# A change to a kernel

A Trainium2 kernel in raw Bass. Each change is traced through the code before it is run; then its result is given, and at the end why.

## The inputs

The reference program's inputs, by name, type and shape:

~~~text
x: float32 [128, 32, 256]
ctx_1024: float32 [128, 257, 256]
L0_xattn_Wq: float32 [256, 256]
L0_xattn_bq: float32 [256]
L0_xattn_Wk: float32 [256, 256]
L0_xattn_bk: float32 [256]
L0_xattn_Wv: float32 [256, 256]
L0_xattn_bv: float32 [256]
L0_xattn_Wo: float32 [256, 256]
L0_xattn_bo: float32 [256]
L0_attn_q_w: float32 [256, 256]
L0_attn_q_b: float32 [256]
L0_attn_k_w: float32 [256, 256]
L0_attn_k_b: float32 [256]
L0_attn_v_w: float32 [256, 256]
L0_attn_v_b: float32 [256]
L0_attn_o_w: float32 [256, 256]
L0_attn_o_b: float32 [256]
L0_attn_qn_scale: float32 [256]
L0_attn_kn_scale: float32 [256]
L0_ffn_gate_w: float32 [256, 8]
L0_ffn_gate_b: float32 [8]
L0_ffn_w1: float32 [8, 256, 1024]
L0_ffn_b1: float32 [8, 1024]
L0_ffn_w2: float32 [8, 1024, 256]
L0_ffn_b2: float32 [8, 256]
~~~

## The kernel

This version passes the check below. Parts that the changes do not touch are left out, as marked.

~~~python
from contextlib import ExitStack
import numpy as np
import concourse.bass as bass
from concourse import mybir
F32 = mybir.dt.float32
F32R = mybir.dt.float32r
BF16 = mybir.dt.bfloat16
I32 = mybir.dt.int32
ALU = mybir.AluOpType
ACT = mybir.ActivationFunctionType
AX = mybir.AxisListType
P = 128
B, L, D = 128, 32, 256
S = 257
SM = 256
H, HD = 16, 16
C = D // P
TB = P // L
T = B * L // P
HH = H // C
MT = H * L // P
E, CAP, F = 8, 160, 1024
FT = F // P
CR = CAP - P
ROW = 2 * D + 2
SCALE = 1.0 / np.sqrt(HD)
# ... lines 27 to 33 left out
def constants():
# ... lines 35 to 51 left out
    put("token", (E * CAP + p)[:, None])
    put("mhalf", -0.5)
    put("sentinel", 0.0)
# ... lines 55 to 60 stand in the diff
def floor0(count):
    return max(count, 0)
def build(nc, a, out):
    ctx = ExitStack()
    with ctx:
        def sb(name, shape, dt=F32):
            return ctx.enter_context(nc.sbuf_tensor(name, shape, dt))
# ... lines 68 to 72 left out
        wq, wk, wv, wo, av, ao = (sb(n, [P, C, D]) for n in ("wq", "wk", "wv", "wo", "av", "ao"))
        aqk = sb("aqk", [P, C, 2 * D])
        gw = sb("gw", [P, C, E])
        const = sb("const", [P, NCONST])
        wk_p, wv_p, av_p = (sb(n, [P, 2, C, D], F32R) for n in ("wk_p", "wv_p", "av_p"))
        b_qz = sb("b_qz", [P, C, 2])
        aqk_p = sb("aqk_p", [P, 2, C, 2 * D], F32R)
# ... lines 80 to 84 left out
        r_qk = sb("r_qk", [P, 2 * D])
        r_g = sb("r_g", [P, E])
        ctxT = sb("ctxT", [P, 2, C, 2, S])
# ... lines 88 to 97 left out
        att = sb("att", [P, C, P])
        xr, x1, x1b, y1, sq = (sb(n, [P, D]) for n in ("xr", "x1", "x1b", "y1", "sq"))
        y1T_p = sb("y1T_p", [P, 2, C, P], F32R)
        qk, qkc, qks = sb("qk", [P, 2 * D]), sb("qkc", [P, 2 * D]), sb("qks", [P, 2 * D])
        qkT = sb("qkT", [P, 2 * C, P])
        qbd2 = sb("qbd2", [P, C, HH, P])
        v2a = sb("v2a", [P, H, HD + 1])
        th, tabs, sneg = (sb(n, [P, 2 * D]) for n in ("th", "tabs", "sneg"))
        ssum, rsum2 = sb("ssum", [P, H]), sb("rsum2", [P, H])
        att2n, att2 = sb("att2n", [P, D]), sb("att2", [P, C, P])
        row = sb("row", [P, ROW])
        y2T = sb("y2T", [P, C, P])
# ... lines 110 to 113 left out
        msq, mse, rrms = sb("msq", [P, 1]), sb("mse", [P, 1]), sb("rrms", [P, 1])
        logit, lm, nlm, ex, se = (sb(n, [P, w]) for n, w in (("logit", E), ("lm", 1), ("nlm", 1), ("ex", E), ("se", 1)))
        eqr, top, oh = sb("eqr", [P, E]), sb("top", [P, 1]), sb("oh", [P, E], BF16)
# ... lines 117 to 124 stand in the diff
        ffb = sb("ffb", [P, E * (FT + C)])
        b1 = ffb[:, 0:E * FT].rearrange("p (e t) -> p e t", e=E)
        b2 = ffb[:, E * FT:E * (FT + C)].rearrange("p (e c) -> p e c", e=E)
# ... lines 128 to 134 left out
        score = ps("score", [P, MT, 512])
        kps, vps = ps("kps", [P, 2 * SM]), ps("vps", [P, C, D])
        shared = ps("shared", [P, 512])
        gather = ps("gather", [P, C, 2, P])
        sh_c = shared[:, 0:C * P].rearrange("p (c n) -> p c n", c=C)
        spare = score[:, 1, 0:C * P]
# ... lines 141 to 147 stand in the diff
            pt_done pta_evac ptb_evac pv_done ext_step
            xrb_done o1_ps x1_step x1_done x1_pow y1_done sq_done rms_step rrms_done x1b_done y1t_ps
# ... lines 150 to 156 stand in the diff
            settled""".split()
        s = {n: sem(n) for n in names}
        ctx_in = [sem("ctx_in0"), sem("ctx_in1")]
        block = ctx.enter_context(nc.Block())
        def settle(eng):
            eng.sem_inc(s["settled"], 1)
        def load_paired(eng, dst, src, done):
            for n in range(C):
                for e in range(C):
# ... lines 166 to 175 stand in the diff
            return k["sin"].rearrange("p (d o) -> p d o", o=2)[:, :, o].unsqueeze(1).to_broadcast([P, 2 * H, HD // 2])
        def once(t, n=0):
            return t == n
        def norms_ahead(i):
            return i <= T - 3
        @block.sync
        def _(sp):
            def load_ctx(t, r):
                sp.wait_ge(s["ctx_parts"], floor0(TB * (t - 1) + 2 * r + 2))
# ... lines 185 to 218 left out
            def body(i, half):
# ... lines 220 to 239 left out
                if s1:
                    if once(i, 1):
                        sp.wait_ge(s["zeroed"], 1)
                    sp.wait_ge(s["qkT_done"], i)
                    send_diag(lambda h: qkT[HD * h:HD * (h + 1), 0:C, :],
                              lambda h: qbd2[HD * h:HD * (h + 1), :, h, :], "qbd2_in")
                if i <= T - 3:
                    load_ctx(i + 2, 1)
# ... lines 248 to 256 stand in the diff
                sp.dma_start(b_[:, r, :], slots[bass.ds(CAP * e + P, CR), columns]).then_inc(s[f"{done}{r}"], 16)
            for r in range(2):
# ... lines 259 to 261 left out
            for i in range(0, E // 2 - 1):
                for r in range(2):
                    e = 2 * i + r
                    sp.wait_ge(s["dt_ps"], e + 1)
# ... lines 266 to 279 left out
        def _(pe):
            mm = nc.tensor.matmul
# ... lines 282 to 291 left out
                    last = nc.tensor.transpose(sh_c[:, c], xn[:, c * P:(c + 1) * P], k["ident"])
# ... lines 293 to 342 left out
            def transpose_probs(t, j, c):
                pe.wait_ge(s["norm_done"], 2 * (TB * t + j) + c + 1)
                for g in range(2):
                    for n in range(2):
                        at = n * HH * L + g * P
# ... lines 348 to 350 left out
            def weighted_values(t, j):
                b = TB * t + j
                pe.wait_ge(s["v_evac"], b + 1)
                if j == 0:
                    pe.wait_ge(s["ext_step"], floor0(2 * t))
                for c in range(C):
                    pe.wait_ge(s["ptb_evac" if c else "pta_evac"], b + 1)
                    for g in range(4):
                        for n in range(2):
                            last = mm(gather[32 * g:32 * g + 32, c, :, j * L:(j + 1) * L],
                                      vv[:, b_slot(j), n, c * P + 32 * g:c * P + 32 * g + 32],
# ... lines 362 to 371 stand in the diff
                for c in range(C):
                    last = nc.tensor.transpose(to[:, c], x[:, c * P:(c + 1) * P], k["ident"])
                last.then_inc(s[done], 1)
            def project_qk(t):
# ... lines 376 to 383 left out
            def project_v2(t, lo, hi):
                pe.wait_ge(s["y1T_parts"], t + 1)
                steps = [(c, x, y) for c in range(C) for x, y in PASSES]
                for c, x, y in steps[lo:hi]:
                    last = mm(spare, y1T_p[:, x, c, :], av_p[:, y, c, :],
                              start=(c, x) == (0, LO), stop=(c, y) == (C - 1, LO))
                if hi == 6:
                    last.then_inc(s["v2_ps"], 1)
            def transpose_qk(t):
                pe.wait_ge(s["rope_done"], t + 1)
# ... lines 394 to 409 stand in the diff
                        pe.wait_ge(s["zeroed"], 2)
# ... lines 411 to 424 stand in the diff
                pe.wait_ge(s["seen_done"], t + 1)
# ... lines 426 to 435 stand in the diff
            turn("xnT_done", 1)
            transpose_queries(0)
# ... lines 438 to 445 left out
            def body(i, half):
                q, xa, s1, s2 = stages(i)
                t1, t2 = i - 1, i - 2
                t3 = (t2 - 1) if i >= 3 else None
                between = {
                    (0, 1): s2 and (lambda: (turn("relu_done", t2 + 1), scores2(t2))),
# ... lines 452 to 458 stand in the diff
                                     s1 and (spare_free(xa, i, 1), transpose_rows(y1, "y1_done", t1, "y1t_ps", spare_c)),
                                     t3 is not None and (spare_free(xa, i, 1, 1), positions(t3))),
                    (1, 4): s2 and (lambda: self_values(t2, range(11, H))),
# ... lines 462 to 468 stand in the diff
                    (3, 3): s1 and (lambda: (spare_free(xa, i, 3), project_v2(t1, 0, 2))),
                    (3, 4): lambda: (s1 and project_v2(t1, 2, 6), s2 and (turn("logit_done", t2 + 1), gate(t2))),
# ... lines 471 to 474 left out
                for j in range(TB):
# ... lines 476 to 491 left out
                    short(j, 4)
                    if xa:
# ... lines 494 to 505 stand in the diff
            turn("dt_evac", 0)
            def transpose_dispatched(i, r):
# ... lines 508 to 511 left out
                    nc.tensor.transpose(dps[:, c, 0:P], y_a[:, r, c * P:(c + 1) * P], k["ident"])
# ... lines 513 to 521 left out
                    nc.tensor.transpose(kps[:, c * P:(c + 1) * P], eo[:, c, 0:P], k["ident"])
                    last = nc.tensor.transpose(vps[0:CR, 0, c * P:(c + 1) * P], eo[:, c, P:CAP], k["ident"])
# ... lines 524 to 559 left out
        def _(act):
# ... lines 561 to 569 left out
            def copy_rows(dst, src, ready, t, done):
                act.wait_ge(s[ready], t + 1)
                af(dst, src, ACT.Copy).then_inc(s[done], 1)
# ... lines 573 to 592 left out
            def keys(t, r, c):
# ... lines 594 to 596 left out
                af(kT[:, r, c, :, 0:SM], kps[:, :].rearrange("p (j s) -> p j s", j=2), ACT.Identity, bias=b_k[:, c:c + 1],
                   scale=1.0).then_inc(s["k_evac"], 1)
# ... lines 599 to 610 left out
            def probsT(t, j):
                b = TB * t + j
                if j == 2:
                    act.wait_ge(s["pt_done"], 2 * b + 1)
                    af(probT[:, 0, :, :].rearrange("p n x -> p (n x)"), score[:, 0, :], ACT.Copy).then_inc(s["pta_evac"], 1)
                act.wait_ge(s["pt_done"], 2 * b + 2)
                af(probT[:, 1, :, :].rearrange("p n x -> p (n x)"), score[:, 2, :], ACT.Copy).then_inc(s["ptb_evac"], 1)
            def rows_hi(t):
                act.wait_ge(s["y1t_ps"], t + 1)
                act.wait_ge(s["v2_ps"], t)
                af(y1T_p[:, HI], spare_c, ACT.Copy).then_inc(s["y1T_hi"], 1)
            def squares(t):
# ... lines 623 to 633 stand in the diff
            def sigmoid_exp(t):
                act.wait_ge(s["relu_done"], t + 1)
                af(sneg[:, :], sneg[:, :], ACT.Exp, scale=float(-SCALE)).then_inc(s["sneg_exp"], 1)
            def gate_exp(t):
                act.wait_ge(s["logit_done"], t + 1)
                act.wait_ge(s["route_step"], floor0(4 * t))
                af(ex[:, :], logit[:, :], ACT.Exp, bias=nlm[:, 0:1], scale=1.0, accum_out=se[:, 0:1]).then_inc(s["ex_done"], 1)
# ... lines 641 to 658 left out
            def body(i, half):
                q, xa, s1, s2 = stages(i)
                t1, t2 = i - 1, i - 2
                for j in range(TB):
# ... lines 663 to 697 left out
                    if j == 0 and s2:
                        sigmoid_abs(t2)
                    if xa:
# ... lines 701 to 712 stand in the diff
                for f in range(FT):
                    if f % 3 == 0:
                        act.wait_ge(s["h_ps"], 3 * e + f // 3 + 1)
                    af(hid[:, f, :], hps[f // 3][:, f % 3, :], ACT.Gelu_apprx_tanh,
                       bias=b1[:, bass.ds(e, 1), f:f + 1].rearrange("p a b -> p (a b)"), scale=1.0).then_inc(s["hid_done"], 1)
# ... lines 718 to 721 left out
        def _(dve):
# ... lines 723 to 739 left out
            def norm_x(t):
                dve.wait_ge(s["xq_in"], 16 * (t + 1))
                norm_stats(xq[:, :], "q", "xn_stat", 3 * t)
                dve.wait_ge(s["xn_pow"], t)
                v.tensor_scalar(ve["q"][:, :], mv["q"][:, 1:2], 1e-5, None, ALU.add).then_inc(s["xn_stat"], 1)
# ... lines 745 to 778 left out
                v.tensor_copy(probT[:, 0, :, :].rearrange("p n x -> p (n x)"), score[:, 0, :]).then_inc(s["pta_evac"], 1)
# ... lines 780 to 789 left out
                v.scalar_tensor_tensor(att[:, :, :], gather[:, :, 1, :], k["odd"], att[:, :, :], ALU.mult, ALU.add
                                       ).then_inc(s["ext_step"], 1)
# ... lines 792 to 796 left out
            def residual1(t):
                dve.wait_ge(s["o1_ps"], t + 1)
                dve.wait_ge(s["xrb_done"], t + 1)
                dve.wait_ge(s["x1b_done"], t)
                v.tensor_tensor(x1[:, :], shared[:, 0:D], xr[:, :], ALU.add).then_inc(s["x1_step"], 1)
            def residual1_stats(t):
                dve.wait_ge(s["x1_step"], 3 * t + 1)
                v.bn_stats(stat["1"][:, :], x1[:, :]).then_inc(s["x1_step"], 1)
            def residual1_mean(t):
                dve.wait_ge(s["x1_step"], 3 * t + 2)
                settle(dve)
                v.bn_aggr(mv["1"][:, :], stat["1"][:, :]).then_inc(s["x1_step"], 1)
                dve.wait_ge(s["x1_step"], 3 * t + 3)
                v.tensor_scalar(ve["1"][:, :], mv["1"][:, 1:2], 1e-5, None, ALU.add).then_inc(s["x1_done"], 1)
            def norm1(t):
                dve.wait_ge(s["x1_pow"], t + 1)
                v.tensor_scalar(y1[:, :], x1[:, :], mv["1"][:, 0:1], rstd["1"][:, 0:1], ALU.subtract, ALU.mult
                                ).then_inc(s["y1_done"], 1)
            def rows_lo(t):
                dve.wait_ge(s["y1T_hi"], t + 1)
                v.tensor_tensor(y1T_p[:, LO], spare_c, y1T_p[:, HI].bitcast(F32), ALU.subtract).then_inc(s["y1T_parts"], 1)
# ... lines 818 to 829 left out
            def rope_add(t):
                dve.wait_ge(s["qkc_done"], t + 1)
                dve.wait_ge(s["qks_done"], t + 1)
                v.tensor_tensor(qk[:, :], qkc[:, :], qks[:, :], ALU.add).then_inc(s["rope_done"], 1)
            def evac_v2(t):
                dve.wait_ge(s["v2_ps"], t + 1)
                v.tensor_tensor(v2a[:, :, 0:HD], spare.rearrange("p (h d) -> p h d", d=HD),
                                r_v2[:, :].rearrange("p (h d) -> p h d", d=HD), ALU.add).then_inc(s["v2_done"], 1)
            def sigmoid_product(t):
# ... lines 839 to 862 stand in the diff
                dve.wait_ge(s["x2_step"], 3 * t + 2)
                settle(dve)
# ... lines 865 to 878 stand in the diff
            def choose(t):
                dve.wait_ge(s["route_step"], 4 * t + 2)
# ... lines 881 to 891 stand in the diff
                dve.wait_ge(s["cum_ps"], t + 1)
                dve.wait_ge(s["oh_done"], t + 1)
                v.tensor_tensor(cumoh[:, :], counts, oh[:, :], ALU.mult).then_inc(s["cum_read"], 1)
                v.tensor_tensor(seen[:, :], seen[:, :], oh[:, :], ALU.add).then_inc(s["seen_done"], 1)
                dve.wait_ge(s["cum_read"], t + 1)
                v.tensor_reduce(pos[:, :], cumoh[:, :], AX.X, ALU.add).then_inc(s["pos_done"], 1)
            v.memset(qbd2[:], 0.0).then_inc(s["zeroed"], 1)
# ... lines 899 to 925 left out
            def body(i, half):
# ... lines 927 to 994 left out
                if s2:
                    norm2(t2)
# ... lines 997 to 1014 stand in the diff
                dve.wait_ge(s["dt_ps"], e + 1)
                dve.wait_ge(s["h_ps"], floor0(3 * e))
# ... lines 1017 to 1045 left out
        def _(pool):
            g = nc.gpsimd
            def power(n, ready, count, t, done):
                pool.wait_ge(s[ready], count)
                g.tensor_tensor(rstd[n][:, :], ve[n][:, :], k["mhalf"], ALU.pow).then_inc(s[done], 1)
            def residual_bias(t):
                pool.wait_ge(s["xr_in"], 16 * (t + 1))
                g.tensor_tensor(xr[:, :], xr[:, :], r_o[:, :], ALU.add).then_inc(s["xrb_done"], 1)
            def rms(t):
                pool.wait_ge(s["sq_done"], t + 1)
                settle(pool)
                g.tensor_scalar(mse[:, :], msq[:, :], 1e-8, None, ALU.add).then_inc(s["rms_step"], 1)
                pool.wait_ge(s["rms_step"], t + 1)
                g.tensor_tensor(rrms[:, :], mse[:, :], k["mhalf"], ALU.pow).then_inc(s["rrms_done"], 1)
            def residual_bias2(t):
                pool.wait_ge(s["y1_done"], t + 1)
                pool.wait_ge(s["x2_step"], floor0(3 * (t - 1) + 1))
                g.tensor_tensor(x1b[:, :], x1[:, :], r_o2[:, :], ALU.add).then_inc(s["x1b_done"], 1)
# ... lines 1064 to 1092 stand in the diff
                pool.wait_ge(s["route_step"], 4 * (t + 1))
                settle(pool)
# ... lines 1095 to 1101 stand in the diff
                t1, t2 = i - 1, i - 2
                if once(i):
                    power("q", "xn_stat", 6, 1, "xn_pow")
# ... lines 1105 to 1111 left out
                if s2:
                    power("2", "x2_done", t2 + 1, t2, "x2_pow")
                if norms_ahead(i):
# ... lines 1115 to 1123 stand in the diff
                    settle(pool)
                    for rows, res in ((x_a, fa), (x_b, fb)):
                        g.indirect_dma_start(out=out, out_offset=bass.IndirectOffsetOnAxis(
# ... lines 1127 to 1129 left out
def kernel(x, ctx_1024, L0_xattn_Wq, L0_xattn_bq, L0_xattn_Wk, L0_xattn_bk, L0_xattn_Wv, L0_xattn_bv, L0_xattn_Wo,
# ... lines 1131 to 1135 left out
    ctxT = np.asarray(ctx_1024).transpose(2, 0, 1)
# ... lines 1137 to 1154 left out
~~~

## The check

Each version is built for the chip and then run in the instruction-level simulator with its race detector on. The run must end, and the outputs must be finite and agree with the reference within bounds. A version can fail by a data race, a semaphore race, a deadlock, NaN or inf, wrong values, a read of memory that it has not written, or a refusal by the build. The simulator fills memory that was never written with NaN and refuses most reads of bytes that still belong to an earlier tile.

## Change 1, to the kernel above

~~~diff
--- before.py
+++ after.py
@@ -55,6 +55,7 @@
     t[:, CONST["sentinel"][0]] = np.full(P, 1 << 20, np.int32).view(np.float32)
     return t
 PASSES = ((1, 0), (0, 0), (0, 1))
+HOLDS = (8, 3, 0, 5, 2, 4, 2, 3, 24)
 HI, LO = 0, 1
 def paired(x):
     return x.rearrange("p (m e x) -> p e m x", m=4, e=C)
@@ -117,8 +118,7 @@
         seen = sb("seen", [P, E], BF16)
         cumoh, pos = sb("cumoh", [P, E]), sb("pos", [P, 1])
         first, slot, off, kept, slotf = (sb(n, [P, 1]) for n in ("first", "slot", "off", "kept", "slotf"))
-        away, token = sb("away", [P, 1]), sb("token", [P, 1])
-        sloti = sb("sloti", [P, 1], I32)
+        sloti, sloti_a, sloti_z = (sb(n, [P, 1], I32) for n in ("sloti", "sloti_a", "sloti_z"))
         w1 = sb("w1", [P, 2, C, F])
         w2 = sb("w2", [P, 2, FT, D])
         ffb_rows = sb("ffb_rows", [E * (FT + C), P])
@@ -141,7 +141,11 @@
         spare2_c = score[:, 3, 0:C * P].rearrange("p (c n) -> p c n", c=C)
         spare_c = spare.rearrange("p (c n) -> p c n", c=C)
         counts = score[:, 3, C * P:C * P + E]
-        sh_heads = shared[:, 0:H * (HD + 1)].rearrange("p (h d) -> p h d", d=HD + 1)
+        sh_heads, k_heads = (x[:, 0:H * (HD + 1)].rearrange("p (h d) -> p h d", d=HD + 1) for x in (shared, kps))
+        A, Z = T - 2, T - 1
+        half_c = score[:, 2, 0:P]
+        last_c = vps[:, 0, :].rearrange("p (c n) -> p c n", c=C)
+        row_z = ctxT[:, 0, 0].rearrange("p j s -> p (j s)")
         names = """const_in wq_in wkv_in weights_in bf_consts scaled zeroed last_in nlast_done bk_done vlast_done last_ps
             xq_in bq_in xr_in xn_stat xn_pow xn_done qt_ps xnT_done q_ps qT_done bq_done
             k_done k_evac v_done v_evac s_done max_done exp_done rsum_done norm_done
@@ -150,7 +154,7 @@
             qk_ps qk_done qkc_done qks_done rope_done v2_ps v2_done qkt_ps qkT_done qbd2_in s2_ps sig_flat
             pv2_ps ssum_step att2n_done at2_ps att2_done o2_ps x2_step x2_done x2_pow y2_done x2_out
             y2t_ps y2T_done g_ps route_step logit_done ex_done oh_done cum_ps pos_step cum_read seen_done pos_done
-            slot_step slot_done sent slots_init slots_zero away_done top_done
+            slot_step slot_done sent slots_init slots_zero top_done qbd_act qbd_dve sloti_done
             th_done relu_done tabs_done sneg_exp
             y_in0 y_in1 x_in0 x_in1 w1_in0 w1_in1 w2_in0 w2_in1 ffb_in ffb_ps ffb_done wk_in wv_in dt_ps dt_evac h_ps hid_done eo_ps eo_done et_ps fin_done fin_out0 fin_out1
             wparts_hi wparts_done ctx_hi ctx_parts y1T_hi y1T_parts
@@ -166,10 +170,10 @@
                     eng.dma_start(dst[:, n, e * P:(e + 1) * P].rearrange("p (m x) -> p m x", m=4),
                                   paired(src[n * P:(n + 1) * P, :])[:, e]).then_inc(s[done], 16)
         def tiles(body):
-            for i in range(T + 2):
+            for i in range(T):
                 body(i, i % 2)
         def stages(i):
-            return i <= T - 2, i <= T - 1, 1 <= i <= T, 2 <= i
+            return i <= T - 2, i <= T - 1, 1 <= i, 2 <= i
         def pairs(x):
             return x[:, :].rearrange("p (h d o) -> p h d o", d=HD // 2, o=2)
         def sines(o):
@@ -248,9 +252,13 @@
                 if once(i, 2):
                     load_experts()
                 if s2:
-                    sp.wait_ge(s["x2_done"], i - 1)
-                    sp.dma_start(out[bass.ds(P * (i - 2), P), :], row[:, D:2 * D]).then_inc(s["x2_out"], 16)
+                    store_x2(i - 2, row)
+            def store_x2(t, src):
+                sp.wait_ge(s["x2_done"], t + 1)
+                sp.dma_start(out[bass.ds(P * t, P), :], src[:, D:2 * D]).then_inc(s["x2_out"], 16)
             tiles(body)
+            store_x2(A, row)
+            store_x2(Z, row_z)
             sp.wait_ge(s["sent"], 16 * T)
             def load_rows(e, r, a_, b_, columns, done):
                 sp.dma_start(a_[:, r, :], slots[bass.ds(CAP * e, P), columns]).then_inc(s[f"{done}{r}"], 16)
@@ -362,10 +370,10 @@
                                       probT[:, c, n, 2 * L * g:2 * L * (g + 1)].rearrange("p (h q) -> p h q", h=2),
                                       start=n == 0, stop=n == 1)
                 last.then_inc(s["pv_done"], 1)
-            def project_out(x, w, ready, count, t, done):
+            def project_out(x, w, ready, count, done, to=shared):
                 pe.wait_ge(s[ready], count)
                 for c in range(C):
-                    last = mm(shared[:, 0:D], x[:, c, :], w[:, c, :], start=c == 0, stop=c == C - 1)
+                    last = mm(to[:, 0:D], x[:, c, :], w[:, c, :], start=c == 0, stop=c == C - 1)
                 last.then_inc(s[done], 1)
             def transpose_rows(x, ready, t, done, to):
                 pe.wait_ge(s[ready], t + 1)
@@ -394,16 +402,16 @@
                 for c in range(2 * C):
                     last = nc.tensor.transpose(shared[:, c * P:(c + 1) * P], qk[:, c * P:(c + 1) * P], k["ident"])
                 last.then_inc(s["qkt_ps"], 1)
-            def scores2(t):
-                pe.wait_ge(s["qbd2_in"], 16 * HH * (t + 1))
+            def scores2(t, to=shared):
+                pe.wait_ge(s["qbd2_in"], 16 * HH * min(t + 1, Z))
                 for c in range(C):
                     for j in range(TB):
-                        last = mm(shared[32 * j:32 * j + 32, c * D:(c + 1) * D], qkT[:, C + c, 32 * j:32 * j + 32],
+                        last = mm(to[32 * j:32 * j + 32, c * D:(c + 1) * D], qkT[:, C + c, 32 * j:32 * j + 32],
                                   qbd2[:, c, :, 32 * j:32 * j + 32], start=True, stop=True)
                 last.then_inc(s["s2_ps"], 1)
-            def self_values(t, heads):
+            def self_values(t, heads, to=shared, bank="shared", ends=(H - 1,)):
                 if heads[0] == 0:
-                    turn("att2n_done", t + 1)
+                    turn("att2n_done", t + len(ends), bank)
                     pe.wait_ge(s["sig_flat"], t + 1)
                     pe.wait_ge(s["v2_done"], t + 1)
                     if once(t):
@@ -411,14 +419,14 @@
                 for h in heads:
                     for j in range(TB):
                         rows = slice(32 * j, 32 * j + 32)
-                        last = mm(shared[rows, h * (HD + 1):(h + 1) * (HD + 1)], th[rows, h * L:(h + 1) * L], v2a[rows, h, :],
+                        last = mm(to[rows, h * (HD + 1):(h + 1) * (HD + 1)], th[rows, h * L:(h + 1) * L], v2a[rows, h, :],
                                   start=True, stop=True)
-                if heads[-1] == H - 1:
+                if heads[-1] in ends:
                     last.then_inc(s["pv2_ps"], 1)
-            def gate(t):
+            def gate(t, to=shared):
                 pe.wait_ge(s["y2T_done"], t + 1)
                 for c in range(C):
-                    last = mm(shared[:, 0:E], y2T[:, c, :], gw[:, c, :], start=c == 0, stop=c == C - 1)
+                    last = mm(to[:, 0:E], y2T[:, c, :], gw[:, c, :], start=c == 0, stop=c == C - 1)
                 last.then_inc(s["g_ps"], 1)
             def positions(t):
                 pe.wait_ge(s["oh_done"], t + 1)
@@ -426,10 +434,10 @@
                 pe.wait_ge(s["bf_consts"], 2)
                 mm(counts, tri_bf[:, :], oh[:, :], start=True, stop=False)
                 mm(counts, ones_bf[:, :], seen[:, :], start=False, stop=True).then_inc(s["cum_ps"], 1)
-            reader = ["const_in", 16]
-            def turn(sem_name, count):
-                pe.wait_ge(s[reader[0]], reader[1])
-                reader[:] = sem_name, count
+            reader = {"shared": ("const_in", 16), "kps": ("k_evac", C * B // 2)}
+            def turn(sem_name, count, bank="shared"):
+                pe.wait_ge(s[reader[bank][0]], reader[bank][1])
+                reader[bank] = sem_name, count
             def spare_free(xa, t, j, c=0):
                 if xa:
                     pe.wait_ge(s["exp_done"], 2 * (TB * t + j) + c + 1)
@@ -452,7 +460,7 @@
                     (0, 2): once(i) and (lambda: (turn("vlast_done", C), last_rows())),
                     (0, 3): xa and (lambda: keys(i, 1, 1, 0, 1)),
                     (0, 4): s1 and (lambda: (turn("x1_step", 3 * t1 + 1),
-                                             project_out(att, wo, "ext_step", 2 * t1 + 2, t1, "o1_ps"))),
+                                             project_out(att, wo, "ext_step", 2 * t1 + 2, "o1_ps"))),
                     (1, 0): q and (lambda: (turn("xnT_done", i + 2), transpose_queries(i + 1))),
                     (1, 1): s2 and (lambda: self_values(t2, range(0, 6))),
                     (1, 2): lambda: (s2 and self_values(t2, range(6, 11)),
@@ -462,7 +470,7 @@
                     (2, 0): s1 and (lambda: (turn("qk_done", t1 + 1), project_qk(t1))),
                     (2, 1): s2 and (lambda: (spare_free(xa, i, 2), transpose_rows(att2n, "att2n_done", t2, "at2_ps", spare_c))),
                     (2, 4): s2 and (lambda: (turn("x2_step", 3 * t2 + 1),
-                                             project_out(att2, ao, "att2_done", t2 + 1, t2, "o2_ps"))),
+                                             project_out(att2, ao, "att2_done", t2 + 1, "o2_ps"))),
                     (3, 0): s1 and (lambda: (turn("qkT_done", t1 + 1), transpose_qk(t1))),
                     (3, 1): q and (lambda: (turn("qT_done", i + 2), project_queries(i + 1))),
                     (3, 2): s2 and (lambda: (spare_free(xa, i, 3, 1), transpose_rows(row, "y2_done", t2, "y2t_ps", spare2_c))),
@@ -494,12 +502,78 @@
                         weighted_values(i, j)
             def transpose_biases():
                 pe.wait_ge(s["ffb_in"], 32)
-                pe.wait_ge(s["k_evac"], C * B // 2)
+                pe.wait_ge(s["v_evac"], B)
                 n = E * (FT + C)
-                nc.tensor.transpose(kps[:, 0:n], ffb_rows[:, :], k["ident"][0:n, 0:n]).then_inc(s["ffb_ps"], 1)
+                nc.tensor.transpose(vps[:, 1, 0:n], ffb_rows[:, :], k["ident"][0:n, 0:n]).then_inc(s["ffb_ps"], 1)
+            def transpose_half(c0, to, count):
+                pe.wait_ge(s["rope_done"], count)
+                for c in range(C):
+                    last = nc.tensor.transpose(to[c], qk[:, (c0 + c) * P:(c0 + c + 1) * P], k["ident"])
+                last.then_inc(s["qkt_ps"], 1)
+            def transpose_chunk(x, c, ready, count, to, done):
+                pe.wait_ge(s[ready], count)
+                nc.tensor.transpose(to[:, c], x[:, c * P:(c + 1) * P], k["ident"]).then_inc(s[done], 1)
+            def hold(n):
+                for _ in range(n):
+                    mm(score[:, 0, :], wk_p[:, HI, 0, 0:P], aqk_p[:, HI, 0, :], start=True, stop=True)
+            def drain():
+                turn("relu_done", A + 1, "kps")
+                scores2(A, kps)
+                transpose_biases()
+                pe.wait_ge(s["pta_evac"], B)
+                pe.wait_ge(s["ptb_evac"], B)
+                turn("x1_step", 3 * Z + 1)
+                project_out(att, wo, "ext_step", 2 * Z + 2, "o1_ps")
+                hold(HOLDS[0])
+                pe.wait_ge(s["v2_done"], A + 1)
+                transpose_rows(y1, "y1_done", Z, "y1t_ps", spare_c)
+                self_values(A, range(0, 6), kps, "kps")
+                turn("qk_done", Z + 2)
+                project_qk(Z)
+                self_values(A, range(6, 11), kps, "kps")
+                positions(A - 1)
+                hold(HOLDS[1])
+                pe.wait_ge(s["ffb_done"], 1)
+                transpose_half(0, (half_c, last_c[:, 1, :]), Z + 1)
+                self_values(A, range(11, H), kps, "kps")
+                project_v2(Z, 0, 6)
+                turn("qkT_done", Z + 1)
+                transpose_half(C, (sh_c[:, 0, :], sh_c[:, 1, :]), Z + 2)
+                hold(HOLDS[2])
+                pe.wait_ge(s["qbd_dve"], HH)
+                transpose_rows(att2n, "att2n_done", A, "at2_ps", last_c)
+                turn("relu_done", Z + 1)
+                pe.wait_ge(s["qbd_act"], HH)
+                scores2(Z)
+                hold(HOLDS[3])
+                self_values(Z, range(0, 8), ends=(7, H - 1))
+                turn("x2_step", 3 * A + 1, "kps")
+                project_out(att2, ao, "att2_done", A + 1, "o2_ps", kps)
+                self_values(Z, range(8, H))
+                transpose_chunk(att2n, 0, "att2n_done", Z + 1, last_c, "at2_ps")
+                hold(HOLDS[4])
+                transpose_chunk(att2n, 1, "att2n_done", Z + 2, last_c, "at2_ps")
+                turn("x2_step", 3 * Z + 1)
+                for c in range(C):
+                    pe.wait_ge(s["att2_done"], Z + 1 + c)
+                    last = mm(shared[:, 0:D], att2[:, c, :], ao[:, c, :], start=c == 0, stop=c == C - 1)
+                last.then_inc(s["o2_ps"], 1)
+                transpose_rows(row, "y2_done", A, "y2t_ps", spare2_c)
+                hold(HOLDS[5])
+                turn("logit_done", A + 1, "kps")
+                gate(A, kps)
+                hold(HOLDS[6])
+                positions(A)
+                pe.wait_ge(s["y2T_done"], A + 1)
+                transpose_rows(row_z, "y2_done", Z, "y2t_ps", spare2_c)
+                turn("logit_done", Z + 1)
+                gate(Z)
+                hold(HOLDS[7])
+                pe.wait_ge(s["cum_read"], Z)
+                positions(Z)
+                hold(HOLDS[8])
             tiles(body)
-            transpose_biases()
-            positions(T - 1)
+            drain()
             hps = [score[:, m, 0:3 * CAP].rearrange("p (f n) -> p f n", f=3) for m in range(3)]
             dps = shared[:, 0:C * CAP].rearrange("p (c n) -> p c n", c=C)
             ops_ = score[:, 3, 0:C * CAP].rearrange("p (c n) -> p c n", c=C)
@@ -623,11 +697,12 @@
                 act.wait_ge(s["y1_done"], t + 1)
                 act.wait_ge(s["rms_step"], t)
                 af(sq[:, :], y1[:, :], ACT.Square, scale=float(1 / np.sqrt(D)), accum_out=msq[:, 0:1]).then_inc(s["sq_done"], 1)
-            def sigmoid_tanh(t):
+            def sigmoid_tanh(t, at=shared):
                 act.wait_ge(s["s2_ps"], t + 1)
                 act.wait_ge(s["pv2_ps"], t)
-                af(th[:, :], shared[:, :], ACT.Tanh, scale=float(SCALE / 2)).then_inc(s["th_done"], 1)
-                af(sneg[:, :], shared[:, :], ACT.Relu, scale=-1.0).then_inc(s["relu_done"], 1)
+                af(th[:, :], at[:, :], ACT.Tanh, scale=float(SCALE / 2)).then_inc(s["th_done"], 1)
+                if t < Z:
+                    af(sneg[:, :], at[:, :], ACT.Relu, scale=-1.0).then_inc(s["relu_done"], 1)
             def sigmoid_abs(t):
                 act.wait_ge(s["th_done"], t + 1)
                 af(tabs[:, :], th[:, :], ACT.Abs).then_inc(s["tabs_done"], 1)
@@ -701,12 +776,43 @@
                         probsT(i, j)
                     if j == 0 and s2:
                         sigmoid_exp(t2)
+            def query_blocks():
+                act.wait_ge(s["qkt_ps"], Z + 1)
+                act.wait_ge(s["s2_ps"], A + 1)
+                for h in range(HH):
+                    r = slice(32 * (h // 2), 32 * (h // 2) + 32)
+                    af(qbd2[r, 0, h, :], half_c[r], ACT.Copy, scale=k["odd" if h % 2 else "even"][r]
+                       ).then_inc(s["qbd_act"], 1)
+            def copy_chunk(dst, src, ready, count, done):
+                act.wait_ge(s[ready], count)
+                af(dst, src, ACT.Copy).then_inc(s[done], 1)
+            def drain():
+                gate_exp(A - 1)
+                sigmoid_tanh(A, kps)
+                sigmoid_abs(A)
+                sigmoid_exp(A)
+                act.wait_ge(s["ffb_ps"], 1)
+                af(ffb[:, :], vps[:, 1, 0:E * (FT + C)], ACT.Copy).then_inc(s["ffb_done"], 1)
+                rows_hi(Z)
+                squares(Z)
+                query_blocks()
+                copy_chunk(qkT[:, C:2 * C, :], sh_c, "qkt_ps", Z + 2, "qkT_done")
+                sigmoid_tanh(Z)
+                sigmoid_exp(Z)
+                act.wait_ge(s["o2_ps"], A)
+                copy_rows(att2[:, :, :], last_c, "at2_ps", A, "att2_done")
+                act.wait_ge(s["o2_ps"], A + 1)
+                for c in range(C):
+                    copy_chunk(att2[:, c, :], last_c[:, c, :], "at2_ps", Z + 1 + c, "att2_done")
+                copy_rows(y2T[:, :, :], spare2_c, "y2t_ps", A, "y2T_done")
+                gate_exp(A)
+                act.wait_ge(s["g_ps"], A + 1)
+                copy_rows(y2T[:, :, :], spare2_c, "y2t_ps", Z, "y2T_done")
+                gate_exp(Z)
             tiles(body)
-            gate_exp(T - 1)
+            drain()
             hps = [score[:, m, 0:3 * CAP].rearrange("p (f n) -> p f n", f=3) for m in range(3)]
             af(gelu_table[:, :], k["ones"][:, 0:1], ACT.Gelu_apprx_tanh)
-            act.wait_ge(s["ffb_ps"], 1)
-            af(ffb[:, :], kps[:, 0:E * (FT + C)], ACT.Copy).then_inc(s["ffb_done"], 1)
             act.wait_ge(s["ffb_done"], 1)
             def hidden(e):
                 act.wait_ge(s["eo_ps"], e)
@@ -839,24 +945,27 @@
                 dve.wait_ge(s["sneg_exp"], t + 1)
                 dve.wait_ge(s["tabs_done"], t + 1)
                 v.scalar_tensor_tensor(th[:, :], tabs[:, :], 1.0, sneg[:, :], ALU.add, ALU.mult).then_inc(s["sig_flat"], 1)
-            def inverse2(t):
+            def inverse2(t, at=sh_heads):
                 dve.wait_ge(s["pv2_ps"], t + 1)
-                v.tensor_scalar(ssum[:, :], sh_heads[:, :, HD], 2e-8, None, ALU.add).then_inc(s["ssum_step"], 1)
+                v.tensor_scalar(ssum[:, :], at[:, :, HD], 2e-8, None, ALU.add).then_inc(s["ssum_step"], 1)
                 dve.wait_ge(s["ssum_step"], 2 * t + 1)
                 v.reciprocal(rsum2[:, :], ssum[:, :]).then_inc(s["ssum_step"], 1)
-            def weigh2(t):
+            def weigh2(t, at=sh_heads):
                 dve.wait_ge(s["ssum_step"], 2 * t + 2)
                 dve.wait_ge(s["at2_ps"], t)
-                v.tensor_tensor(att2n[:, :].rearrange("p (h d) -> p h d", d=HD), sh_heads[:, :, 0:HD],
+                v.tensor_tensor(att2n[:, :].rearrange("p (h d) -> p h d", d=HD), at[:, :, 0:HD],
                                 rsum2[:, :].unsqueeze(2).to_broadcast([P, H, HD]), ALU.mult).then_inc(s["att2n_done"], 1)
-            def residual2(t):
+            def residual2(t, at=shared, row=row):
                 dve.wait_ge(s["o2_ps"], t + 1)
                 if once(t):
                     dve.wait_ge(s["slots_zero"], 16 * (E * CAP // P))
-                dve.wait_ge(s["sent"], 16 * t)
-                dve.wait_ge(s["x2_out"], 16 * t)
-                v.tensor_tensor(row[:, D:2 * D], shared[:, 0:D], x1b[:, :], ALU.add).then_inc(s["x2_step"], 1)
-            def residual2_stats(t):
+                if t < Z:
+                    dve.wait_ge(s["sent"], 16 * t)
+                    dve.wait_ge(s["x2_out"], 16 * t)
+                else:
+                    dve.wait_ge(s["x1b_done"], T)
+                v.tensor_tensor(row[:, D:2 * D], at[:, 0:D], x1b[:, :], ALU.add).then_inc(s["x2_step"], 1)
+            def residual2_stats(t, row=row):
                 dve.wait_ge(s["x2_step"], 3 * t + 1)
                 v.bn_stats(stat["2"][:, :], row[:, D:2 * D]).then_inc(s["x2_step"], 1)
             def residual2_mean(t):
@@ -865,14 +974,14 @@
                 v.bn_aggr(mv["2"][:, :], stat["2"][:, :]).then_inc(s["x2_step"], 1)
                 dve.wait_ge(s["x2_step"], 3 * t + 3)
                 v.tensor_scalar(ve["2"][:, :], mv["2"][:, 1:2], 1e-5, None, ALU.add).then_inc(s["x2_done"], 1)
-            def norm2(t):
+            def norm2(t, row=row):
                 dve.wait_ge(s["x2_pow"], t + 1)
                 v.tensor_scalar(row[:, 0:D], row[:, D:2 * D], mv["2"][:, 0:1], rstd["2"][:, 0:1], ALU.subtract, ALU.mult
                                 ).then_inc(s["y2_done"], 1)
-            def logits(t):
+            def logits(t, at=shared):
                 dve.wait_ge(s["g_ps"], t + 1)
                 dve.wait_ge(s["ex_done"], t)
-                v.tensor_tensor(logit[:, :], shared[:, 0:E], r_g[:, :], ALU.add).then_inc(s["route_step"], 1)
+                v.tensor_tensor(logit[:, :], at[:, 0:E], r_g[:, :], ALU.add).then_inc(s["route_step"], 1)
                 dve.wait_ge(s["route_step"], 4 * t + 1)
                 v.tensor_reduce(lm[:, :], logit[:, :], AX.X, ALU.max).then_inc(s["route_step"], 1)
                 v.tensor_reduce(nlm[:, :], logit[:, :], AX.X, ALU.max, negate=True).then_inc(s["logit_done"], 1)
@@ -881,11 +990,11 @@
                 v.scalar_tensor_tensor(eqr[:, :], logit[:, :], lm[:, 0:1], k["rank"], ALU.is_equal, ALU.mult
                                        ).then_inc(s["route_step"], 1)
                 dve.wait_ge(s["route_step"], 4 * t + 3)
-                dve.wait_ge(s["slot_done"], t)
+                dve.wait_ge(s["slot_done"], min(t, A))
                 v.tensor_reduce(top[:, :], eqr[:, :], AX.X, ALU.max).then_inc(s["top_done"], 1)
                 dve.wait_ge(s["top_done"], t + 1)
                 v.tensor_scalar(oh[:, :], eqr[:, :], top[:, 0:1], None, ALU.is_equal).then_inc(s["oh_done"], 1)
-            def gate_weight(t):
+            def gate_weight(t, row=row):
                 dve.wait_ge(s["ex_done"], t + 1)
                 v.reciprocal(row[:, 2 * D:2 * D + 1], se[:, :]).then_inc(s["route_step"], 1)
             def position(t):
@@ -997,18 +1106,126 @@
                 if xa:
                     normalise(i, 3)
                     probsT(i, 3)
+                if norms_ahead(i):
+                    norm_x(i + 2)
                 if s1:
                     evac_v2(t1)
-                if norms_ahead(i):
-                    norm_x(i + 2)
                 if s2:
                     logits(t2)
                 if once(i):
                     setup_parts()
+            def half(x, g):
+                return x[:, g * D:(g + 1) * D]
+            def rotate_half(g):
+                def heads(x):
+                    return half(x, g).rearrange("p (h d) -> p h d", d=HD)
+                def pair(x, o):
+                    return half(x, g).rearrange("p (h d o) -> p h d o", d=HD // 2, o=2)[:, :, :, o]
+                def sine(o):
+                    return k["sin"].rearrange("p (d o) -> p d o", o=2)[:, :, o].unsqueeze(1).to_broadcast([P, H, HD // 2])
+                dve.wait_ge(s["qk_ps"], T)
+                dve.wait_ge(s["rrms_done"], T)
+                v.scalar_tensor_tensor(half(qk, g), half(shared, g), rrms[:, 0:1], half(r_qk, g), ALU.mult, ALU.add
+                                       ).then_inc(s["qk_done"], 1)
+                dve.wait_ge(s["qk_done"], T + g)
+                v.tensor_tensor(heads(qkc), heads(qk), k["cos"].unsqueeze(1).to_broadcast([P, H, HD]), ALU.mult
+                                ).then_inc(s["qkc_done"], 1)
+                for o in range(2):
+                    last = v.tensor_tensor(pair(qks, o), pair(qk, 1 - o), sine(o), ALU.mult)
+                last.then_inc(s["qks_done"], 1)
+                dve.wait_ge(s["qkc_done"], T + g)
+                dve.wait_ge(s["qks_done"], T + g)
+                v.tensor_tensor(half(qk, g), half(qkc, g), half(qks, g), ALU.add).then_inc(s["rope_done"], 1)
+            def query_blocks():
+                dve.wait_ge(s["qkt_ps"], T)
+                dve.wait_ge(s["s2_ps"], A + 1)
+                for h in range(HH):
+                    r = slice(32 * (h // 2), 32 * (h // 2) + 32)
+                    v.tensor_scalar(qbd2[r, 1, h, :], last_c[r, 1, :], k["odd" if h % 2 else "even"][r], None, ALU.mult
+                                    ).then_inc(s["qbd_dve"], 1)
+            def sigmoid_parts():
+                dve.wait_ge(s["s2_ps"], T)
+                dve.wait_ge(s["sig_flat"], Z)
+                v.tensor_scalar(sneg[:, :], shared[:, :], -1.0, 0.0, ALU.mult, ALU.max).then_inc(s["relu_done"], 1)
+                evac_v2(Z)
+                dve.wait_ge(s["th_done"], T)
+                v.scalar_tensor_tensor(tabs[:, :], th[:, :], -1.0, th[:, :], ALU.mult, ALU.max).then_inc(s["tabs_done"], 1)
+                dve.wait_ge(s["sneg_exp"], T)
+                dve.wait_ge(s["tabs_done"], T)
+                v.scalar_tensor_tensor(th[:, :], tabs[:, :], 1.0, sneg[:, :], ALU.add, ALU.mult).then_inc(s["sig_flat"], 1)
+            def weigh_half(c):
+                h = slice(HH * c, HH * (c + 1))
+                at = 2 * Z + 2 * c
+                dve.wait_ge(s["pv2_ps"], T + c)
+                v.tensor_scalar(ssum[:, h], sh_heads[:, h, HD], 2e-8, None, ALU.add).then_inc(s["ssum_step"], 1)
+                dve.wait_ge(s["ssum_step"], at + 1)
+                v.reciprocal(rsum2[:, h], ssum[:, h]).then_inc(s["ssum_step"], 1)
+                dve.wait_ge(s["ssum_step"], at + 2)
+                dve.wait_ge(s["at2_ps"], Z)
+                v.tensor_tensor(att2n[:, c * P:(c + 1) * P].rearrange("p (h d) -> p h d", d=HD), sh_heads[:, h, 0:HD],
+                                rsum2[:, h].unsqueeze(2).to_broadcast([P, HH, HD]), ALU.mult).then_inc(s["att2n_done"], 1)
+            def slot_base(t, row):
+                n = 6 * (t - A)
+                dve.wait_ge(s["top_done"], t + 1)
+                dve.wait_ge(s["slot_done"], A)
+                v.tensor_scalar(row[:, 2 * D + 1:ROW].bitcast(I32), k["token"], float(P * t - E * CAP), None, ALU.add
+                                ).then_inc(s["sloti_done"], 1)
+                v.tensor_scalar(slotf[:, :], top[:, :], -float(CAP), float(E * CAP - 1 - P * t), ALU.mult, ALU.add
+                                ).then_inc(s["sloti_done"], 1)
+                dve.wait_ge(s["sloti_done"], n + 2)
+                v.tensor_tensor(first[:, :], slotf[:, :], k["token"], ALU.subtract).then_inc(s["sloti_done"], 1)
+            def slot_number(t, to):
+                n = 6 * (t - A)
+                dve.wait_ge(s["pos_done"], t + 1)
+                dve.wait_ge(s["sloti_done"], n + 3)
+                v.tensor_tensor(off[:, :], first[:, :], pos[:, :], ALU.add).then_inc(s["sloti_done"], 1)
+                dve.wait_ge(s["sloti_done"], n + 4)
+                v.scalar_tensor_tensor(kept[:, :], pos[:, :], float(CAP), off[:, :], ALU.is_le, ALU.mult
+                                       ).then_inc(s["sloti_done"], 1)
+                dve.wait_ge(s["sloti_done"], n + 5)
+                v.scalar_tensor_tensor(to[:, :], kept[:, :], float(P * t), k["token"], ALU.add, ALU.add
+                                       ).then_inc(s["sloti_done"], 1)
+            def drain():
+                extract(Z)
+                choose(A - 1)
+                gate_weight(A - 1)
+                residual1(Z)
+                residual1_stats(Z)
+                residual1_mean(Z)
+                sigmoid_product(A)
+                norm1(Z)
+                rows_lo(Z)
+                rotate_half(0)
+                position(A - 1)
+                rotate_half(1)
+                query_blocks()
+                inverse2(A, k_heads)
+                weigh2(A, k_heads)
+                sigmoid_parts()
+                weigh_half(0)
+                residual2(A, kps)
+                residual2_stats(A)
+                weigh_half(1)
+                residual2_mean(A)
+                norm2(A)
+                residual2(Z, shared, row_z)
+                residual2_stats(Z, row_z)
+                residual2_mean(Z)
+                logits(A, kps)
+                choose(A)
+                norm2(Z, row_z)
+                slot_base(A, row)
+                gate_weight(A)
+                position(A)
+                slot_number(A, sloti_a)
+                logits(Z)
+                choose(Z)
+                slot_base(Z, row_z)
+                gate_weight(Z, row_z)
+                position(Z)
+                slot_number(Z, sloti_z)
             tiles(body)
-            choose(T - 1)
-            gate_weight(T - 1)
-            position(T - 1)
+            drain()
             dps = shared[:, 0:C * CAP]
             ops_ = score[:, 3, 0:C * CAP].rearrange("p (c n) -> p c n", c=C)
             def dispatched(e):
@@ -1064,29 +1281,26 @@
             def slot_numbers(t):
                 pool.wait_ge(s["top_done"], t + 1)
                 settle(pool)
-                g.tensor_scalar(first[:, :], top[:, :], -float(CAP), float(E * CAP - 1), ALU.mult, ALU.add
+                g.tensor_scalar(first[:, :], top[:, :], -float(CAP), float(E * CAP - 1 - P * t), ALU.mult, ALU.add
                                 ).then_inc(s["slot_step"], 1)
-                g.tensor_scalar(token[:, :], away[:, :], -float(E * CAP), None, ALU.add).then_inc(s["slot_step"], 1)
+                g.tensor_scalar(slotf[:, :], k["token"], float(P * t - E * CAP), None, ALU.add).then_inc(s["slot_step"], 1)
                 pool.wait_ge(s["slot_step"], 7 * t + 2)
+                g.tensor_copy(row[:, 2 * D + 1:ROW].bitcast(I32), slotf[:, :]).then_inc(s["slot_step"], 1)
+                g.tensor_tensor(slot[:, :], first[:, :], k["token"], ALU.subtract).then_inc(s["slot_step"], 1)
+                pool.wait_ge(s["slot_step"], 7 * t + 4)
                 pool.wait_ge(s["pos_done"], t + 1)
-                settle(pool)
-                g.tensor_copy(row[:, 2 * D + 1:ROW].bitcast(I32), token[:, :]).then_inc(s["slot_step"], 1)
-                g.tensor_tensor(slot[:, :], first[:, :], pos[:, :], ALU.add).then_inc(s["slot_step"], 1)
-                pool.wait_ge(s["slot_step"], 7 * t + 4)
-                g.tensor_tensor(off[:, :], slot[:, :], away[:, :], ALU.subtract).then_inc(s["slot_step"], 1)
+                g.tensor_tensor(off[:, :], slot[:, :], pos[:, :], ALU.add).then_inc(s["slot_step"], 1)
                 pool.wait_ge(s["slot_step"], 7 * t + 5)
                 settle(pool)
                 g.tensor_scalar(kept[:, :], pos[:, :], float(CAP), off[:, 0:1], ALU.is_le, ALU.mult).then_inc(s["slot_step"], 1)
                 pool.wait_ge(s["slot_step"], 7 * t + 6)
-                g.tensor_tensor(slotf[:, :], kept[:, :], away[:, :], ALU.add).then_inc(s["slot_step"], 1)
+                g.tensor_tensor(slotf[:, :], kept[:, :], k["token"], ALU.add).then_inc(s["slot_step"], 1)
                 pool.wait_ge(s["slot_step"], 7 * t + 7)
                 pool.wait_ge(s["sent"], 16 * t)
                 settle(pool)
-                g.tensor_copy(sloti[:, :], slotf[:, :]).then_inc(s["slot_done"], 1)
-                g.tensor_scalar(away[:, :], away[:, :], float(P), None, ALU.add).then_inc(s["away_done"], 1)
+                g.tensor_scalar(sloti[:, :], slotf[:, :], float(P * t), None, ALU.add).then_inc(s["slot_done"], 1)
                 pool.wait_ge(s["slot_done"], t + 1)
-                pool.wait_ge(s["away_done"], t + 2)
-            def send(t):
+            def send(t, sloti=sloti, row=row):
                 if once(t):
                     pool.wait_ge(s["slots_zero"], 16 * (E * CAP // P))
                 pool.wait_ge(s["y2_done"], t + 1)
@@ -1095,7 +1309,6 @@
                 g.indirect_dma_start(out=slots, out_offset=bass.IndirectOffsetOnAxis(sloti[:, 0:1], 0), in_=row[:, :],
                                      in_offset=None, bounds_check=E * CAP - 1, oob_is_err=False).then_inc(s["sent"], 16)
             pool.wait_ge(s["const_in"], 16)
-            g.tensor_copy(away[:, :], k["token"]).then_inc(s["away_done"], 1)
             power("q", "xn_stat", 3, 0, "xn_pow")
             def body(i, half):
                 q, xa, s1, s2 = stages(i)
@@ -1115,9 +1328,21 @@
                     power("q", "xn_stat", 3 * (i + 3), i + 2, "xn_pow")
                 if s1:
                     residual_bias2(t1)
+            def drain():
+                residual_bias(Z)
+                power("1", "x1_done", Z + 1, Z, "x1_pow")
+                rms(Z)
+                slot_numbers(A - 1)
+                send(A - 1)
+                power("2", "x2_done", A + 1, A, "x2_pow")
+                residual_bias2(Z)
+                power("2", "x2_done", Z + 1, Z, "x2_pow")
+                pool.wait_ge(s["sloti_done"], 6)
+                send(A, sloti_a)
+                pool.wait_ge(s["sloti_done"], 12)
+                send(Z, sloti_z, row_z)
             tiles(body)
-            slot_numbers(T - 1)
-            send(T - 1)
+            drain()
             for i in range(0, E // 2):
                 for r in range(2):
                     pool.wait_ge(s["fin_done"], 2 * i + r + 1)
~~~

### Trace

1. Hunks in order. T = 32, A = 30, Z = 31, HH = 8, TB = 4.
- `HOLDS` added.
- `away` and `token` dropped; `sloti_a`, `sloti_z` added.
- New views: `k_heads` (kps), `half_c` (score bank 2), `last_c` (`vps[:, 0]`), `row_z` (ctxT slot 0, 514 columns = ROW).
- Semaphores `qbd_act`, `qbd_dve`, `sloti_done` in, `away_done` out.
- `tiles` runs 0..31 instead of 0..33.
- SP: `store_x2` for A and Z after the loop.
- PE: destination parameters, `turn` per bank, biases moved to `vps[:, 1]`, `hold`, `drain`.
- ACT: Relu skipped for Z, `query_blocks`, `drain`.
- DVE: parameters, `norm_x` moved up, half-wise helpers, slot arithmetic, `drain`.
- Pool: slot numbers without `away`, `drain`.

2. State after the loop. Body 31 has t1 = 30, t2 = 29, t3 = 28. Stage-1 counters stand at 31, stage-2 counters at 30, `ssum_step` at 60, `cum_ps` at 29.

3. qbd2 for tile Z. `16 * HH * min(t + 1, Z)` is 128·31 for t = 30, met by SP's `send_diag` in body 31. ACT writes `qbd2[r, 0, h]` after `qkt_ps` ≥ 32 and `s2_ps` ≥ 31, so after `scores2(A)` has read it. DVE writes `qbd2[r, 1, h]` under the same two waits. PE waits `qbd_dve` ≥ 8 and `qbd_act` ≥ 8 before `scores2(Z)`. Does it wait for the key half of qkT? ACT copies that after its `qbd_act` increments. `turn("qkT_done", Z + 1)` stores 32, and `turn("relu_done", Z + 1)` waits on it just before `scores2(Z)`; that closes it. Partition starts are 0, 32, 64, 96; the lines defining `k["even"]` are left out.

4. The vps bank, 2 KiB per partition, holds both `last_c` and the biases. `transpose_biases` waits `v_evac` ≥ 128. ACT reads the biases, and PE waits `ffb_done` before `transpose_half(0)`. DVE's reads are covered by `qbd_dve` before `transpose_rows(att2n, A)`. ACT's copy gives `att2_done` = 31, awaited by `project_out(att2, ao, ...)` before chunk 0.
Chunk 1 is the question. Chunk 0 raises `at2_ps` to 32, and ACT then reads `last_c[:, 0]`. Chunk 1 waits only `att2n_done` ≥ 33 and writes `last_c[:, 1]`, same bank, same quadrants. `att2_done` ≥ 32 is awaited only after that transpose. `weigh_half(1)` waits `pv2_ps` ≥ 33 and `at2_ps` ≥ 31, nothing from ACT. The Trainium skill, PSUM — Partial Sum Buffer, states that two engines on one bank and quadrant collide even on disjoint columns. This pair is unordered.

5. Score bank 1 (`spare`). `transpose_rows(y1, Z)` waits `v2_done` ≥ 31. ACT `rows_hi(Z)` reads, then DVE `rows_lo(Z)` after `y1T_hi`; `project_v2(Z)` waits `y1T_parts` ≥ 32. `evac_v2(Z)` writes v2a: does `self_values(A)` still read it? `sigmoid_parts` waits `s2_ps` ≥ 32, raised by a matmul later in PE order, and the Trainium skill, TensorE: Matmul & The Clock Gate, has matmuls completing in program order. Ordered.

6. kps. The first `turn(..., "kps")` waits `k_evac` ≥ 128. `self_values(A, range(0, 6))` waits `relu_done` ≥ 31 and stores `att2n_done` 31. `project_out(..., kps)` waits on that, and `gate(A, kps)` waits `x2_step` ≥ 91. The chain holds.

7. `shared` after `scores2(Z)`, which raises `s2_ps` to 32.
ACT: `act.wait_ge(s["s2_ps"], t + 1)` (32), `pv2_ps` ≥ 31, then `af(th, at[:, :], ACT.Tanh)` reads all 512 columns of `shared`.
DVE: `dve.wait_ge(s["s2_ps"], T)`, `sig_flat` ≥ 31, then `v.tensor_scalar(sneg, shared[:, :], ...)` reads the same 512 columns.
Does either wait on the other? `th_done` ≥ 32 is awaited only after the `tensor_scalar`. ACT waits `relu_done` ≥ 32 only in `sigmoid_exp(Z)`, after the Tanh. `pv2_ps` = 31 and `sig_flat` = 31 are reached earlier. Both reads are released by one increment. The PSUM page counts a ScalarE read against a VectorE read on one bank and quadrant as a collision. Before the change ACT made both reads. This pair has no order on any schedule.

8. `shared` with halves of heads. `self_values(Z, range(0, 8), ends=(7, 15))` stores `att2n_done` 33 and raises `pv2_ps` to 32 at head 7. DVE `weigh_half(0)` waits `pv2_ps` ≥ 32 and reads columns 0..135. PE runs `project_out(..., kps)`, whose waits (`att2n_done` ≥ 31, `att2_done` ≥ 31) are long met, then `self_values(Z, range(8, H))`. With `heads[0]` = 8 no wait is issued, and it writes columns 136..271 of the same bank on all four quadrants. A PE write and a DVE read of one bank are released together, unordered.

9. Counts for deadlock. `qk_done` goes 31→33 through the two `rotate_half` calls, matching `turn("qk_done", Z + 2)`. `rope_done` reaches 32, 33; `qkt_ps` 32, 33. `ssum_step`: A gives 62, `at` = 62 then 64, reaching 66. `att2n_done`, `at2_ps`, `att2_done` each go 31, 32, 33. `sloti_done` gives 6 per tile. `slot_done` ends at 30, hence `min(t, A)`. DVE `position(A - 1)` needs `positions(A - 1)`, which PE issues before `transpose_half(0)`. `residual2(A)` needs `sent` ≥ 480: pool's `send(29)` needs `pos_done` 30, earlier in DVE order. `residual_bias2(Z)` needs `x2_step` ≥ 91, given before `residual2(Z)` waits `x1b_done` ≥ 32. No cycle shows.

10. Score bank 3. `positions(A)` writes `counts`; ACT's y2T copy for A is covered by `gate(A)` waiting `y2T_done`. The `row_z` transpose into `spare2_c` follows `positions(A)`, while DVE `position(A)` reads `counts` after `cum_ps` ≥ 31. `cum_read` ≥ 31 is awaited only later, before `positions(Z)`. A fourth unordered same-bank pair, later in time.

11. SBUF scratch. `slot_base(A)` rewrites `slotf` and `first` after `slot_done` ≥ 30. `row_z` overlays ctxT slot 0; its readers are left out. `hold` writes score bank 0 after `pta_evac` ≥ 128, from `wk_p` and `aqk_p`, whose writers are left out.

12. Slot arithmetic. Old `away` = E·CAP + p + P·t. New `off` = first − token + pos with P·t folded into `first`, which equals old slot − away. The final value kept + token + P·t matches, and the token index is p + P·t.

13. Weighing. Values and counts agree, and the printed lines show no deadlock or refusal. Several unordered same-bank PSUM pairs are new. The first met is step 7, ACT's Tanh against DVE's `tensor_scalar` on `shared`, unordered on every schedule. Steps 8, 4 and 10 follow, with a write involved. The detector may judge by bytes, in which case these pairs go unreported: each touches disjoint columns or only reads. The forecast is a PSUM bank conflict reported as a data race.

Verdict before the run: it fails with a data race (chance of passing: 40 in 100).

### Result

The version failed with a data race.

~~~text
PsumBankConflict: PSUM bank conflict (core 0): DVE READ(shared) and the earlier Activation READ(shared) both use PSUM bank 6, partitions 0-31, and nothing orders them: the earlier instruction is Activation instruction #1680 and engine DVE is only synchronized with Activation instructions through #1679.
Prior Instruction I-17095 : ACT Activation wait:S[pv2_ps]>=31 out=[dt.float32@th_set:[[512, 128], [1, 512]]] in=[dt.float32@shared_set:[[512, 128], [1, 512]], 0, 0.125, 0] func=ActivationFunctionType.Tanh  update:S[th_done]++1
Current Instruction I-22350 : DVE TensorScalarPtr wait:S[sig_flat]>=31 out=[dt.float32@sneg_set:[[512, 128], [1, 512]]] in=[dt.float32@shared_set:[[512, 128], [1, 512]], -1, 0] op0=AluOpType.mult reverse0=False op1=AluOpType.max reverse1=False apply_transpose=False is_tensor_scalar_addr=False is_scalar_tensor_tensor=False is_tensor_tensor_scan=False negate_second_output=False  update:S[relu_done]++1
~~~

## Trying a fix

Step 7 found it: Activation #1680 is `sigmoid_tanh(Z)`'s Tanh, waiting `pv2_ps` ≥ 31; the DVE instruction, waiting `sig_flat` ≥ 31, is `sigmoid_parts`' `tensor_scalar`. Both read `shared`, bank 6. The patch orders this pair and the same slip in steps 4, 8 and 10.

~~~diff
--- before.py
+++ after.py
@@ -550,7 +550,9 @@
                 turn("x2_step", 3 * A + 1, "kps")
                 project_out(att2, ao, "att2_done", A + 1, "o2_ps", kps)
+                pe.wait_ge(s["att2n_done"], Z + 1)
                 self_values(Z, range(8, H))
                 transpose_chunk(att2n, 0, "att2n_done", Z + 1, last_c, "at2_ps")
                 hold(HOLDS[4])
+                pe.wait_ge(s["att2_done"], Z + 1)
                 transpose_chunk(att2n, 1, "att2n_done", Z + 2, last_c, "at2_ps")
                 turn("x2_step", 3 * Z + 1)
@@ -566,9 +568,9 @@
                 positions(A)
                 pe.wait_ge(s["y2T_done"], A + 1)
+                pe.wait_ge(s["cum_read"], Z)
                 transpose_rows(row_z, "y2_done", Z, "y2t_ps", spare2_c)
                 turn("logit_done", Z + 1)
                 gate(Z)
                 hold(HOLDS[7])
-                pe.wait_ge(s["cum_read"], Z)
                 positions(Z)
                 hold(HOLDS[8])
@@ -1147,7 +1149,7 @@
                 dve.wait_ge(s["s2_ps"], T)
                 dve.wait_ge(s["sig_flat"], Z)
+                dve.wait_ge(s["th_done"], T)
                 v.tensor_scalar(sneg[:, :], shared[:, :], -1.0, 0.0, ALU.mult, ALU.max).then_inc(s["relu_done"], 1)
                 evac_v2(Z)
-                dve.wait_ge(s["th_done"], T)
                 v.scalar_tensor_tensor(tabs[:, :], th[:, :], -1.0, th[:, :], ALU.mult, ALU.max).then_inc(s["tabs_done"], 1)
                 dve.wait_ge(s["sneg_exp"], T)
~~~

Tanh gives `th_done` 32 before DVE reads `shared`. PE then waits for `att2n_done` 32, `att2_done` 32 and `cum_read` 31, each given by work that needs only earlier PE instructions, so no cycle forms. The main risks are faults still hidden: `send(Z)` no longer waits for `send(A)`'s scatter into `slots`, and the readers of the ctxT slot under `row_z` are left out. A pass is likelier than not. Chance of passing: 72 in 100.

The patched version passed the check.

The run confirms that the four waits, two added and two moved, together satisfy the check (the patched version was not run on a chip). It does not prove singly the waits for steps 4, 8 and 10, as neither run reported those pairs. The patch cures the fault and gives up overlaps: DVE's negated scores with ACT's Tanh, heads 8..15 with `weigh_half(0)`, chunk 1 with ACT's copy of chunk 0, and the `row_z` transpose with `position(A)`.

## Why change 1 failed

The rule comes from the Trainium skill, PSUM — Partial Sum Buffer: two engines on one bank and quadrant collide, reads against reads included. Before the change ACT made both reads, Tanh then Relu, in its own queue order; `if t < Z` left the second, for the last tile, to DVE.

By that page, overlapping reads on a chip raise a collision error and mostly return wrong data (not run).

The trace in hindsight. Step 7 decided it, and it holds. The doubt in step 13, that the detector "may judge by bytes" or let reads pass, is settled for read against read on the same columns; disjoint columns were not reached.

The faults of steps 4, 8 and 10 were not reported, as the first run stopped earlier. The patched version orders all three, so its pass does not tell whether the check would have reported them. Steps 3 and 11 left points open on left-out lines; the patched version leaves those lines alone and passed. It also leaves `send(Z)` without a wait for the scatter of `send(A)`, and the check reported nothing there. `pos`, counted through `seen`, gives the kept tokens different rows of `slots`, and the others fall outside `bounds_check`.

Step 8 goes too far in one remark: `att2_done` ≥ 31 need not be long met, because ACT gives it only after `sigmoid_exp(Z)`. That copy does not wait for `weigh_half(0)`, so the pair was unordered as step 8 concludes.

To carry over. When one of two PSUM reads moves to another engine, check that a semaphore orders the two readers per bank and quadrant, or that they use different banks or different quadrants; a shared wait on the producer releases both together.
